# A change to a kernel

A Trainium2 kernel in raw Bass. Each change is traced through the code before it is run; then its result is given, and at the end why.

## The inputs

From the reference program:

~~~python
kernel_name = 'mk_flamingo_gated_d1_seqx_r4_0e3946'
~~~

The reference program's inputs, by name, type and shape:

~~~text
x: float32 [4, 512, 512]
ctx_2048: float32 [4, 512, 512]
g_xattn: float32 [1]
g_ffn: float32 [1]
L0_ffn_gate_w: float32 [16, 512]
L0_ffn_gate_b: float32 [16]
L0_ffn_w1: float32 [16, 352, 512]
L0_ffn_b1: float32 [16, 352]
L0_ffn_w2: float32 [16, 512, 352]
L0_ffn_b2: float32 [16, 512]
L0_ffn_w3: float32 [16, 352, 512]
L0_ffn_b3: float32 [16, 352]
L0_ffn_ws1: float32 [704, 512]
L0_ffn_bs1: float32 [704]
L0_ffn_ws2: float32 [512, 704]
L0_ffn_bs2: float32 [512]
L0_ffn_ws3: float32 [704, 512]
L0_ffn_bs3: float32 [704]
~~~

## The kernel

This version passes the check below. Parts that the changes do not touch are left out, as marked.

~~~python
from contextlib import ExitStack
import concourse.bass as bass
from concourse import mybir
F32 = mybir.dt.float32
F32R = mybir.dt.float32r
I32 = mybir.dt.int32
ALU = mybir.AluOpType
ACT = mybir.ActivationFunctionType
AX = mybir.AxisListType
P = 128
NB = 4
BT = 512
NT = BT // P
T = NB * BT
D = 512
KC = D // P
E = 16
TOP_K = 6
H = 352
HS = 704
HID = E * H + HS
CH = -(-HID // P)
W = 3 * D + 2
UNIT = 32
UPC = P // UNIT
UNITS = CH * UPC
UE = H // UNIT
STEPS = CH * NB
BODY = 2 * NB
LOOPS = (STEPS - 2) // BODY
FP8_MAX = 448.0
ACT_EPS = 1e-4
W_EPS = 1e-6
LN_EPS = 1e-5
EXP_MASK = 0x7F800000
FP8_LEAST = 2.0 ** -6
FP8_ROUND = 1.5 * 2.0 ** 20
ABSENT = -1e30
TAKEN = -3e38
T_USES = 2 * NT + 2
SC = 4
GCH = 7 + 2 * NT
X_USES = 2 * NT + 1
def build(nc, t):
    assert H % UNIT == 0 and HS % UNIT == 0 and CH % 2 == 0
    with ExitStack() as ctx:
        def sb(name, shape, dt=F32):
            return ctx.enter_context(nc.sbuf_tensor(name + "_sb", shape, dt))
        def sem(name):
            return ctx.enter_context(nc.semaphore(name))
        xT_hi = sb("xT_hi", [P, KC, T], F32R)
        xT_lo = sb("xT_lo", [P, KC, T], F32R)
# ... lines 53 to 70 left out
        ctx_v = sb("ctx_v", [P, KC * D])
# ... lines 72 to 74 left out
        ctx_s = sb("ctx_s", [P, 4, 16])
        xa = sb("xa", [P, NT, D])
        xm = sh
        xs = sb("xs", [P, 4, 16])
        a_hi, a_lo = h_hi, h_lo
        xb = sb("xb", [P, NT, D])
        stat = sb("stat", [P, 2, NT, 6])
        mv = sb("mv", [P, 2, NT, 2])
        rs = sb("rs", [P, 5, 2, NT])
# ... lines 84 to 90 left out
        cexp = nc.dram_tensor("cexp", [UNITS, T], F32).ap()
        bank = [ctx.enter_context(nc.psum_tensor(f"bank{i}", [P, 512], F32)) for i in range(8)]
        psA, psB, psY = bank[0:2], bank[2:4], bank[4:6]
        psT, psX = bank[6:8], bank[4:6]
        S = {}
        for n in ("gates_in", "x_in", "ctx_in", "set_up", "tanh_done", "gate_hi_done", "gate_lo_done",
                  "cmax", "call", "cscale", "cv", "cm", "cq", "chi", "clo",
                  "st1", "st2", "aggr", "powd", "rstd", "xn1", "xn2", "amax", "xsc", "xv", "xmg", "xq", "xdq",
                  "tp1", "tp2", "t_hi1", "t_hi2", "psT_free", "xmm", "psX_free", "gmm", "gtp", "gch", "gexp", "cwd",
                  "cwtp", "cstored", "bmm",
                  "w_in", "w_hi_done", "w_lo_done", "a_ready", "b_ready", "silu_done",
                  "sc_done", "h_done", "hi_done", "lo_done", "y_ready", "y_free", "stored"):
            S[n] = sem(n)
        SEED, SEEDED = 1, ("tp1", "tp2", "xmm", "gtp", "cwtp", "psT_free", "psX_free")
        c_in = [sem(f"c_in{b}") for b in range(NB)]
        block = ctx.enter_context(nc.Block())
        def val(k, o, per=1, extra=0):
            return k * (BODY * per) + (o * per + extra)
        @block.sync
        def _(sp):
            sp.sem_inc(S["cstored"], 16 * SEED)
            sp.dma_start(y[:, 0:NT, :], t["x"][0:BT].rearrange("(n p) d -> p n d", p=P)).then_inc(S["x_in"], 16)
            sp.dma_start(ctx_v[:].rearrange("p (c n) -> p c n", c=KC),
                         t["ctxT"][0].rearrange("(c p) n -> p c n", p=P)).then_inc(S["ctx_in"], 16)
            sp.dma_start(ident[:], t["ident"]).then_inc(S["gates_in"], 16)
            sp.dma_start(gate_raw[:], t["gate_wT"].rearrange("(c p) e -> p c e", p=P)).then_inc(S["gates_in"], 16)
            sp.dma_start(tanh_g[:, 0:1], t["g_xattn"].partition_broadcast(P)).then_inc(S["gates_in"], 16)
            sp.dma_start(tanh_g[:, 1:2], t["g_ffn"].partition_broadcast(P)).then_inc(S["gates_in"], 16)
            sp.dma_start(gate_bias[:], t["gate_b"].partition_broadcast(P)).then_inc(S["gates_in"], 16)
            sp.dma_start(bias_o[:], t["bias_o"]).then_inc(S["gates_in"], 16)
            sp.dma_start(w_raw[:], t["w_all"][0]).then_inc(S["w_in"], 16)
            x_t = t["x"].rearrange("(b n p) d -> b p n d", p=P, n=NT)
            ctx_t = t["ctxT"].rearrange("b (c p) n -> b p c n", p=P)
            ctx_dst = ctx_v[:].rearrange("p (c n) -> p c n", c=KC)
            def spread_c(b):
                sp.wait_ge(S["psT_free"], SEED + T_USES * (b + 1))
                cols = bass.ds(b * BT, BT)
                sp.dma_start(cexp[0:E * UE, cols].rearrange("(e u) n -> e u n", u=UE),
                             cwT[0:E, :].unsqueeze(1).broadcast_to([E, UE, BT])).then_inc(S["cstored"], 16)
                sp.dma_start(cexp[E * UE:UNITS, cols].rearrange("(e u) n -> e u n", e=1),
                             cwT[E:E + 1, :].unsqueeze(1).broadcast_to([1, UNITS - E * UE, BT])
                             ).then_inc(S["cstored"], 16)
            with sp.Fori(0, NB - 1) as b:
                sp.wait_ge(S["x_in"], 16 * (b + 1))
                sp.dma_start(y[:, bass.ds((b + 1) * NT, NT), :], x_t[bass.ds(b + 1, 1)].squeeze(0)
                             ).then_inc(S["x_in"], 16)
                sp.wait_ge(S["clo"], b + 1)
                sp.dma_start(ctx_dst, ctx_t[bass.ds(b + 1, 1)].squeeze(0)).then_inc(S["ctx_in"], 16)
                spread_c(b)
            spread_c(NB - 1)
            sp.wait_ge(S["cstored"], 16 * SEED + 32 * NB)
            def load_c(g, b):
                src = cexp[bass.ds(g * UPC, UPC), b * BT:(b + 1) * BT]
                sp.dma_start(c_bc[:, b, :], src.unsqueeze(1).broadcast_to([UPC, UNIT, BT])
                             ).then_inc(c_in[b], 16)
            for b in range(NB):
                load_c(0, b)
            def step(k, o):
                b, g = o % NB, k * 2 + o // NB
                sp.wait_ge(S["sc_done"], val(k, o, 1, 1))
                load_c(g + 1, b)
                if b == 2:
                    sp.wait_ge(S["w_lo_done"], g + 2)
                    sp.dma_start(w_raw[:], t["w_all"][bass.ds(g + 2, 1)].squeeze(0)).then_inc(S["w_in"], 16)
            sp.wait_ge(S["w_lo_done"], 1)
            sp.dma_start(w_raw[:], t["w_all"][1]).then_inc(S["w_in"], 16)
            step(0, 0)
            step(0, 1)
            with sp.Fori(0, LOOPS) as k:
                for o in range(2, BODY + 2):
                    step(k, o)
            for o in range(BODY * LOOPS + 2, STEPS - NB):
                sp.wait_ge(S["sc_done"], o + 1)
                load_c(o // NB + 1, o % NB)
            out_t = t["out"].rearrange("(b n p) d -> b p n d", p=P, n=NT)
            for b in range(NB):
                sp.wait_ge(S["y_free"], 2 + NT * (STEPS - NB + b + 1))
                sp.dma_start(out_t[b], y[:, b * NT:(b + 1) * NT, :]).then_inc(S["stored"], 16)
            sp.wait_ge(S["stored"], 16 * NB)
        def wait_apart(e, name, value):
            register = e.to_reg(value)
            e.wait_ge(S["set_up"], 5)
            e.wait_ge(S[name], register)
        def prep(e, name, b, n, per):
            e.wait_ge(S[name], b * per + n + (SEED if name in SEEDED else 0))
        def rounds(e, round_):
            round_(0, True, False)
            with e.Fori(1, NB) as r:
                round_(r, True, True)
            round_(NB, False, True)
        @block.gpsimd
        def _(pool):
            pool.memset(const_half[:], -0.5).then_inc(S["set_up"], 1)
            pool.memset(biased[:], ABSENT).then_inc(S["set_up"], 1)
            pool.memset(gate_hi[:].bitcast(F32), 0.0).then_inc(S["set_up"], 1)
            pool.memset(gate_lo[:].bitcast(F32), 0.0).then_inc(S["set_up"], 1)
            pool.memset(mv[:], 1.0).then_inc(S["set_up"], 1)
            pool.wait_ge(S["set_up"], 5)
            cv16 = ctx_v[:].rearrange("p (q n) -> p q n", n=P)
            def round_(r, first, second):
                wait_apart(pool, "aggr", r + 1)
                pool.tensor_scalar(rs[:, 0], mv[:, :, :, 1], LN_EPS, None, ALU.add).then_inc(S["powd"], 1)
                prep(pool, "powd", r, 1, 2)
                pool.tensor_tensor(rs[:, 1], rs[:, 0], const_half[:], ALU.pow).then_inc(S["powd"], 1)
                if not first:
                    return
                wait_apart(pool, "cmax", r + 1)
                pool.partition_all_reduce(ctx_s[:, 1, :], ctx_s[:, 0, :], P, bass.bass_isa.ReduceOp.max
                                          ).then_inc(S["call"], 1)
                prep(pool, "cscale", r, SC, SC)
                pool.tensor_tensor(cv16, cv16, ctx_s[:, 2, :].unsqueeze(2).broadcast_to([P, 16, P]), ALU.mult
                                   ).then_inc(S["cv"], 1)
                prep(pool, "xmg", r, 2, 2)
                for i in range(NT):
                    pool.tensor_tensor(xa[:, i, :], xa[:, i, :], xm[:, i, :], ALU.add).then_inc(S["xq"], 1)
                for i in range(NT):
                    prep(pool, "xq", r, i + 1, 2 * NT)
                    pool.tensor_tensor(xa[:, i, :], xa[:, i, :], xm[:, i, :], ALU.subtract).then_inc(S["xq"], 1)
                prep(pool, "cm", r, 2, 2)
                pool.tensor_tensor(ctx_v[:], ctx_v[:], ctx_m[:], ALU.add).then_inc(S["cq"], 1)
                prep(pool, "cq", r, 1, 3)
                pool.tensor_tensor(ctx_v[:], ctx_v[:], ctx_m[:], ALU.subtract).then_inc(S["cq"], 1)
                prep(pool, "cq", r, 2, 3)
                pool.tensor_tensor(cv16, cv16, ctx_s[:, 3, :].unsqueeze(2).broadcast_to([P, 16, P]), ALU.mult
                                   ).then_inc(S["cq"], 1)
            rounds(pool, round_)
            def split_lo(g, j):
                pool.wait_ge(S["w_hi_done"], 2 * g + 2)
                pool.tensor_tensor(w_lo[j][:], w_raw[:, 0:3 * D], w_hi[j][:].bitcast(F32), ALU.subtract
                                   ).then_inc(S["w_lo_done"], 1)
            def step(k, o, last=False):
                b, j = o % NB, o % 2
                pool.wait_ge(S["silu_done"], val(k, o, 1, 1))
                pool.wait_ge(c_in[b], (k * 2 + o // NB + 1) * 16)
                pool.tensor_tensor(silu[:, j, :], silu[:, j, :], c_bc[:, b, :], ALU.mult).then_inc(S["sc_done"], 1)
                if b == 2 and not last:
                    split_lo(k * 2 + o // NB + 1, (o // NB + 1) % 2)
            split_lo(0, 0)
            step(0, 0)
            step(0, 1)
            with pool.Fori(0, LOOPS) as k:
                for o in range(2, BODY + 2):
                    step(k, o)
            for o in range(BODY * LOOPS + 2, STEPS):
                step(0, o, last=o >= STEPS - NB)
        @block.scalar
        def _(act):
            def copy(out, in_):
                return nc.scalar.activation(out, in_, ACT.Copy)
            def split_hi(j):
                copy(bias_h[:, j, :], w_raw[:, 3 * D:W]).then_inc(S["w_hi_done"], 1)
                copy(w_hi[j][:], w_raw[:, 0:3 * D]).then_inc(S["w_hi_done"], 1)
            act.wait_ge(S["gates_in"], 16 * 6)
            nc.scalar.activation(tanh_g[:], tanh_g[:], ACT.Tanh).then_inc(S["tanh_done"], 1)
            act.wait_ge(S["set_up"], 5)
            copy(gate_hi[:, :, 0:E], gate_raw[:]).then_inc(S["gate_hi_done"], 1)
            act.wait_ge(S["w_in"], 16)
            split_hi(0)
            def round_(r, first, second):
                b = r - 1
                for i in range(NT if second else 0):
                    prep(act, "tp1", b, i + 1, NT)
                    act.wait_ge(S["xmm"], SEED + b * NT + max(i - 1, 0))
                    copy(a_hi[i % 2][:], psT[i % 2][:]).then_inc(S["t_hi1"], 1)
                prep(act, "rstd", r, 5, 5)
                for half, dst in ((1, xb), (0, xa)):
                    if not (second if half else first):
                        continue
                    act.wait_ge(S["tp2" if half else "tp1"], SEED + b * NT if half else SEED + r * NT)
                    for i in range(NT):
                        row = (b if half else r) * NT + i
                        nc.scalar.activation(dst[:, i, :], y[:, bass.ds(row, 1), :].squeeze(1), ACT.Identity,
                                             bias=rs[:, 4, half, i:i + 1], scale=rs[:, 3, half, i:i + 1]
                                             ).then_inc(S["xn2" if half else "xn1"], 1)
                if second:
                    for i in range(NT):
                        prep(act, "tp2", b, i + 1, NT)
                        copy(xT_hi[:, :, bass.ds(b * BT + i * P, P)],
                             psT[i % 2][:].rearrange("p (c n) -> p c n", c=KC)).then_inc(S["t_hi2"], 1)
                    prep(act, "gmm", b, 1, 1)
                    act.wait_ge(S["gtp"], SEED + b)
                    copy(score[:], psX[0][0:E, :]).then_inc(S["psX_free"], 1)
                    act.wait_ge(S["psT_free"], SEED + b * T_USES + 2 * NT + 1)
                    nc.scalar.activation(gt[:, 1], gt[:, 0], ACT.Exp).then_inc(S["gexp"], 1)
                if first:
                    for i in range(NT):
                        prep(act, "xq", r, NT + i + 1, 2 * NT)
                        for c in range(KC):
                            q = xa[:, i, c * P:(c + 1) * P]
                            nc.scalar.activation(q, q, ACT.Copy, scale=xs[:, 3, i * KC + c:i * KC + c + 1]
                                                 ).then_inc(S["xdq"], 1)
                if second:
                    prep(act, "cwtp", b, 1, 1)
                    act.wait_ge(S["cstored"], 16 * SEED + b * 32)
                    act.wait_ge(S["psX_free"], SEED + b * X_USES)
                    copy(cwT[:], psT[1][0:E + 1, :]).then_inc(S["psT_free"], 1)
                if first:
                    prep(act, "cq", r, 3, 3)
                    act.wait_ge(S["xmm"], SEED + r * NT)
                    copy(ctx_hi[:].rearrange("p c n -> p (c n)"), ctx_v[:]).then_inc(S["chi"], 1)
            rounds(act, round_)
            def step(k, o, last=False):
                b, j = o % NB, o % 2
                g = k * 2 + o // NB
                act.wait_ge(S["a_ready"], val(k, o, 1, 1))
                if o > 1:
                    act.wait_ge(S["h_done"], val(k, o, 1, -1))
                nc.scalar.activation(silu[:, j, :], psA[j][:], ACT.Silu, bias=bias_h[:, (o // NB) % 2, 0:1]
                                     ).then_inc(S["silu_done"], 1)
                if b == 1 and not last:
                    act.wait_ge(S["w_in"], g * 16 + 32)
                    if o > 1:
                        act.wait_ge(S["y_ready"], g * (NB * NT))
                    split_hi((o // NB + 1) % 2)
                act.wait_ge(S["h_done"], val(k, o, 1, 1))
                if o > 1:
                    act.wait_ge(S["y_ready"], val(k, o, NT, -NT))
                copy(h_hi[j][:], h32[:, j, :]).then_inc(S["hi_done"], 1)
            step(0, 0)
            step(0, 1)
# ... lines 311 to 316 left out
        def _(dve):
            V = nc.vector
# ... lines 319 to 325 left out
            V.tensor_copy(cw[:, :, E:E + 1], tanh_g[:, 1:2].unsqueeze(1).broadcast_to([P, NT, 1])
                          ).then_inc(S["gate_lo_done"], 1)
            def scales(s, name, b):
                prep(dve, name, b, 1, SC)
                V.reciprocal(s[:, 2, :], s[:, 1, :]).then_inc(S[name], 1)
                V.tensor_scalar(s[:, 3, :], s[:, 1, :], 1.0 / FP8_MAX, None, ALU.mult).then_inc(S[name], 1)
                prep(dve, name, b, 2, SC)
                V.tensor_scalar(s[:, 2, :], s[:, 2, :], FP8_MAX, None, ALU.mult).then_inc(S[name], 1)
                prep(dve, name, b, SC, SC)
            def magic(v, m, name, b):
                V.tensor_scalar(m[:].bitcast(I32), v[:].bitcast(I32), EXP_MASK, None, ALU.bitwise_and
                                ).then_inc(S[name], 1)
                prep(dve, name, b, 1, 2)
                V.tensor_scalar(m[:], m[:], FP8_LEAST, FP8_ROUND, ALU.max, ALU.mult).then_inc(S[name], 1)
            xa16 = xa[:].rearrange("p i (c n) -> p (i c) n", n=P)
            cv16 = ctx_v[:].rearrange("p (q n) -> p q n", n=P)
            def round_(r, first, second):
                b = r - 1
                def row(n, i):
                    return y[:, bass.ds(n * NT + i, 1), :].squeeze(1)
                def attention_lo(i):
                    prep(dve, "t_hi1", b, i + 1, NT)
                    dve.wait_ge(S["xmm"], SEED + b * NT + max(i - 1, 0))
                    V.tensor_tensor(a_lo[i % 2][:], psT[i % 2][:],
                                    a_hi[i % 2][:].bitcast(F32), ALU.subtract
                                    ).then_inc(S["psT_free"], 1)
                def residual(i):
                    prep(dve, "xmm", b, i + 1, NT)
                    V.scalar_tensor_tensor(row(b, i), psX[i % 2][:], tanh_g[:, 0:1], row(b, i), ALU.mult, ALU.add
                                           ).then_inc(S["psX_free"], 1)
                def ctx_maxima():
                    dve.wait_ge(S["ctx_in"], (r + 1) * 16)
                    V.tensor_reduce(ctx_s[:, 0, :], cv16, AX.X, ALU.max, apply_absolute_value=True
                                    ).then_inc(S["cmax"], 1)
                def x_statistics():
                    dve.wait_ge(S["x_in"], (r + 1) * 16)
                    for i in range(NT):
                        V.bn_stats(stat[:, 0, i, :], row(r, i)).then_inc(S["st1"], 1)
                if second:
                    attention_lo(0)
                    attention_lo(1)
                if first:
                    ctx_maxima()
                if second:
# ... lines 370 to 372 left out
                    attention_lo(3)
                    residual(2)
                if first:
                    x_statistics()
                if second:
                    residual(3)
                    for i in range(NT):
                        wait_apart(dve, "psX_free", SEED + b * X_USES + i + 1)
                        V.bn_stats(stat[:, 1, i, :], row(b, i)).then_inc(S["st2"], 1)
                for half, n in ((0, r), (1, b)):
                    if not (second if half else first):
                        continue
                    for i in range(NT):
                        wait_apart(dve, "st2" if half else "st1", n * NT + i + 1)
                        last = V.bn_aggr(mv[:, half, i, :], stat[:, half, i, :])
                last.then_inc(S["aggr"], 1)
                if first:
                    prep(dve, "call", r, 1, 1)
                    V.tensor_scalar(ctx_s[:, 1, :], ctx_s[:, 1, :], W_EPS, None, ALU.max).then_inc(S["cscale"], 1)
                    scales(ctx_s, "cscale", r)
                prep(dve, "powd", r, 2, 2)
                V.tensor_tensor(rs[:, 2], rs[:, 1], rs[:, 1], ALU.mult).then_inc(S["rstd"], 1)
                prep(dve, "rstd", r, 1, 5)
                V.tensor_tensor(rs[:, 2], rs[:, 2], rs[:, 0], ALU.mult).then_inc(S["rstd"], 1)
                prep(dve, "rstd", r, 2, 5)
                V.tensor_scalar(rs[:, 2], rs[:, 2], -0.5, 1.5, ALU.mult, ALU.add).then_inc(S["rstd"], 1)
                prep(dve, "rstd", r, 3, 5)
                V.tensor_tensor(rs[:, 3], rs[:, 1], rs[:, 2], ALU.mult).then_inc(S["rstd"], 1)
                prep(dve, "rstd", r, 4, 5)
                V.scalar_tensor_tensor(rs[:, 4], mv[:, :, :, 0], -1.0, rs[:, 3], ALU.mult, ALU.mult
                                       ).then_inc(S["rstd"], 1)
                def expert_lo(i):
                    prep(dve, "t_hi2", b, i + 1, NT)
                    cols = bass.ds(b * BT + i * P, P)
                    V.tensor_tensor(xT_lo[:, :, cols], psT[i % 2][:].rearrange("p (c n) -> p c n", c=KC),
                                    xT_hi[:, :, cols].bitcast(F32), ALU.subtract).then_inc(S["psT_free"], 1)
                if first:
                    prep(dve, "xn1", r, NT, NT)
                    V.tensor_reduce(xs[:, 0, :], xa16, AX.X, ALU.max, apply_absolute_value=True
                                    ).then_inc(S["amax"], 1)
                    prep(dve, "amax", r, 1, 1)
                    V.tensor_scalar(xs[:, 1, :], xs[:, 0, :], ACT_EPS, None, ALU.max).then_inc(S["xsc"], 1)
                    scales(xs, "xsc", r)
                if second:
                    expert_lo(0)
                    expert_lo(1)
                if first:
                    V.tensor_tensor(xa16, xa16, xs[:, 2, :].unsqueeze(2).broadcast_to([P, 16, P]), ALU.mult
                                    ).then_inc(S["xv"], 1)
                if second:
                    expert_lo(2)
                    expert_lo(3)
                if first:
                    prep(dve, "xv", r, 1, 1)
                    magic(xa, xm, "xmg", r)
                    prep(dve, "cv", r, 1, 1)
                    magic(ctx_v, ctx_m, "cm", r)
                if second:
                    routing(b)
                    for i in range(NT):
# ... lines 433 to 435 left out
                if first:
                    prep(dve, "chi", r, 1, 1)
                    V.tensor_tensor(ctx_lo[:].rearrange("p c n -> p (c n)"), ctx_v[:],
                                    ctx_hi[:].rearrange("p c n -> p (c n)").bitcast(F32), ALU.subtract
                                    ).then_inc(S["clo"], 1)
            def routing(b):
                prep(dve, "gtp", b, 1, 1)
                ps = psT[0][:, 0:NT * E].rearrange("p (i e) -> p i e", e=E)
                V.tensor_reduce(g1[:, 0, :], ps, AX.X, ALU.max).then_inc(S["gch"], 1)
                prep(dve, "gch", b, 1, GCH)
                V.tensor_tensor(gt[:, 0], ps, g1[:, 0, :].unsqueeze(2).broadcast_to([P, NT, E]), ALU.subtract
                                ).then_inc(S["psT_free"], 1)
                prep(dve, "gexp", b, 1, 1)
                V.tensor_reduce(g1[:, 1, :], gt[:, 1], AX.X, ALU.add).then_inc(S["gch"], 1)
                prep(dve, "gch", b, 2, GCH)
                V.reciprocal(g1[:, 2, :], g1[:, 1, :]).then_inc(S["gch"], 1)
# ... lines 452 to 455 left out
                V.tensor_tensor(biased[:, 0, :, 0:E], gt[:, 2], gate_bias[:].unsqueeze(1).broadcast_to([P, NT, E]),
                                ALU.add).then_inc(S["gch"], 1)
                wait_apart(dve, "gch", b * GCH + 5)
                for i in range(NT):
                    V.max(top8[:, i, :], biased[:, 0, i, 0:E]).then_inc(S["gch"], 1)
                prep(dve, "gch", b, 5 + NT, GCH)
                V.memset(top8[:, :, TOP_K:8], ABSENT).then_inc(S["gch"], 1)
# ... lines 463 to 469 left out
                prep(dve, "gch", b, 7 + 2 * NT, GCH)
                dve.wait_ge(S["cwtp"], SEED + b)
                V.tensor_scalar(cw[:, :, 0:E], gt[:, 0], tanh_g[:, 1:2], None, ALU.mult).then_inc(S["cwd"], 1)
            rounds(dve, round_)
            dve.wait_ge(S["psX_free"], SEED + X_USES * NB)
            dve.nop().then_inc(S["y_free"], 2)
            def add_out(k, o, i):
                dve.wait_ge(S["y_ready"], val(k, o, NT, -NT + i + 1))
                q = ((o - 1) % NB) * NT + i
                V.tensor_tensor(y[:, q, :], psY[i % 2][:], y[:, q, :], ALU.add).then_inc(S["y_free"], 1)
            def step(k, o):
                j = o % 2
# ... lines 482 to 488 left out
                V.scalar_tensor_tensor(h32[:, j, :], psB[j][:], bias_h[:, (o // NB) % 2, 1:2],
                                       silu[:, j, :], ALU.add, ALU.mult).then_inc(S["h_done"], 1)
                if o > 0:
                    add_out(k, o, 2)
# ... lines 493 to 507 left out
        def _(pe):
            def three(out, a_hi, a_lo, b_hi, b_lo, start, stop):
                nc.tensor.matmul(out, a_hi, b_hi, start=start, stop=False)
                nc.tensor.matmul(out, a_hi, b_lo, start=False, stop=False)
                return nc.tensor.matmul(out, a_lo, b_hi, start=False, stop=stop)
            pe.wait_ge(S["gates_in"], 16 * 6)
            pe.wait_ge(S["gate_lo_done"], 2)
            def round_(r, first, second):
                if not second:
                    return
                b = r - 1
                def t_free(n):
                    pe.wait_ge(S["psT_free"], SEED + b * T_USES + max(n - 1, 0))
                def x_free(n):
                    pe.wait_ge(S["psX_free"], SEED + b * X_USES + max(n - 1, 0))
                def transposes(i, src, name, per, signal, use):
                    prep(pe, name, b, per * (i + 1), per * NT)
                    t_free(use)
                    for c in range(KC):
                        last = nc.tensor.transpose(psT[i % 2][:, c * P:(c + 1) * P],
                                                   src[:, i, c * P:(c + 1) * P], ident[:])
                    last.then_inc(S[signal], 1)
                def attend(i):
                    prep(pe, "psT_free", b, i + 1, T_USES)
                    prep(pe, "clo", b, 1, 1)
                    x_free(i)
                    for c in range(KC):
                        last = three(psX[i % 2][:], a_hi[i % 2][:, c * P:(c + 1) * P], a_lo[i % 2][:, c * P:(c + 1) * P], ctx_hi[:, c, :],
                                     ctx_lo[:, c, :], c == 0, c == KC - 1)
                    last.then_inc(S["xmm"], 1)
                for i in range(NT):
                    transposes(i, xa, "xdq", KC, "tp1", i)
                    if i:
                        attend(i - 1)
                attend(NT - 1)
                for i in range(NT):
                    transposes(i, xb, "xn2", 1, "tp2", NT + i)
                pe.wait_ge(S["psT_free"], SEED + b * T_USES + 2 * NT)
                x_free(NT)
                cols = bass.ds(b * BT, BT)
                for c in range(KC):
                    last = three(psX[0][:], gate_hi[:, c, :], gate_lo[:, c, :], xT_hi[:, c, cols],
                                 xT_lo[:, c, cols], c == 0, c == KC - 1)
                last.then_inc(S["gmm"], 1)
                wait_apart(pe, "psX_free", SEED + b * X_USES + NT + 1)
                for i in range(NT):
                    last = nc.tensor.transpose(psT[0][:, i * E:(i + 1) * E], score[:, i * P:(i + 1) * P],
                                               ident[0:E, 0:E])
                last.then_inc(S["gtp"], 1)
                prep(pe, "cwd", b, 1, 1)
                for i in range(NT):
                    last = nc.tensor.transpose(psT[1][0:E + 1, i * P:(i + 1) * P], cw[:, i, :], ident[:])
                last.then_inc(S["cwtp"], 1)
                prep(pe, "psT_free", b, T_USES, T_USES)
                for i in range(NT):
                    x_free(NT + 1 + i)
                    nc.tensor.matmul(psX[(i + 1) % 2][:], cwT[:, i * P:(i + 1) * P], bias_o[:], start=True,
                                     stop=True).then_inc(S["bmm"], 1)
            rounds(pe, round_)
            def up(k, o, which):
                j, w, b = o % 2, (o // NB) % 2, o % NB
                out = (psA, psB)[which][j]
                if o > 1:
                    pe.wait_ge(S["h_done" if which else "silu_done"], val(k, o, 1, -1))
                for c in range(KC):
                    cols = slice(which * D + c * P, which * D + (c + 1) * P)
                    tok = slice(b * BT, (b + 1) * BT)
                    last = three(out[:], w_hi[w][:, cols], w_lo[w][:, cols], xT_hi[:, c, tok], xT_lo[:, c, tok],
                                 c == 0, c == KC - 1)
                last.then_inc(S["b_ready" if which else "a_ready"], 1)
            def down(k, o, i):
                j, w = (o - 1) % 2, ((o - 1) // NB) % 2
                pe.wait_ge(S["y_free"], val(k, o, NT, -NT + i + 1))
                tok = slice(i * P, (i + 1) * P)
                last = three(psY[i % 2][:], h_hi[j][:, tok], h_lo[j][:, tok], w_hi[w][:, 2 * D:3 * D],
                             w_lo[w][:, 2 * D:3 * D], True, True)
                return last
            def step(k, o):
                if o % NB == 0:
                    pe.wait_ge(S["w_lo_done"], k * 2 + o // NB + 1)
                up(k, o, 0)
                if o > 0:
                    pe.wait_ge(S["lo_done"], val(k, o))
                    down(k, o, 0).then_inc(S["y_ready"], 1)
                    down(k, o, 1).then_inc(S["y_ready"], 1)
                up(k, o, 1)
                if o > 0:
                    down(k, o, 2).then_inc(S["y_ready"], 1)
                    down(k, o, 3).then_inc(S["y_ready"], 1)
# ... lines 597 to 601 left out
            for o in range(BODY * LOOPS + 2, STEPS):
                step(0, o)
            pe.wait_ge(S["lo_done"], STEPS)
            for i in range(NT):
                down(0, STEPS, i).then_inc(S["y_ready"], 1)
_OUT = (NB, BT, D)
def kernel(x, ctx_2048, g_xattn, g_ffn, L0_ffn_gate_w, L0_ffn_gate_b, L0_ffn_w1, L0_ffn_b1, L0_ffn_w2, L0_ffn_b2,
# ... lines 609 to 612 left out
    def rows(experts, shared):
        a = np.concatenate([np.asarray(experts).reshape(E * H, -1), np.asarray(shared).reshape(HS, -1)])
        return np.concatenate([a, np.zeros((CH * P - HID, a.shape[1]), a.dtype)])
    def up(w):
        return w.reshape(CH, P, KC, P).transpose(0, 3, 2, 1).reshape(CH, P, D)
# ... lines 618 to 633 left out
    t = {n: nc.dram_tensor(n, a.shape, mybir.dt.from_np(a.dtype), kind="ExternalInput").ap()
         for n, a in arrays.items()}
    t["out"] = nc.dram_tensor("out", (T, D), F32, kind="ExternalOutput").ap()
# ... lines 637 to 640 left out
~~~

## The check

Each version is built for the chip and then run in the instruction-level simulator with its race detector on. The run must end, and the outputs must be finite and agree with the reference within bounds. A version can fail by a data race, a semaphore race, a deadlock, NaN or inf, wrong values, a read of memory that it has not written, or a refusal by the build. The simulator fills memory that was never written with NaN and refuses most reads of bytes that still belong to an earlier tile.

## Change 1, to the kernel above

~~~diff
--- before.py
+++ after.py
@@ -94,7 +94,7 @@
         psT, psX = bank[6:8], bank[4:6]
         S = {}
         for n in ("gates_in", "x_in", "ctx_in", "set_up", "tanh_done", "gate_hi_done", "gate_lo_done",
-                  "cmax", "call", "cscale", "cv", "cm", "cq", "chi", "clo",
+                  "cmax", "call", "cscale", "cv", "cm", "cq", "cdq", "chi", "clo",
                   "st1", "st2", "aggr", "powd", "rstd", "xn1", "xn2", "amax", "xsc", "xv", "xmg", "xq", "xdq",
                   "tp1", "tp2", "t_hi1", "t_hi2", "psT_free", "xmm", "psX_free", "gmm", "gtp", "gch", "gexp", "cwd",
                   "cwtp", "cstored", "bmm",
@@ -130,10 +130,10 @@
                 sp.dma_start(cexp[E * UE:UNITS, cols].rearrange("(e u) n -> e u n", e=1),
                              cwT[E:E + 1, :].unsqueeze(1).broadcast_to([1, UNITS - E * UE, BT])
                              ).then_inc(S["cstored"], 16)
+            for b in range(1, NB):
+                sp.wait_ge(S["x_in"], 16 * b)
+                sp.dma_start(y[:, b * NT:(b + 1) * NT, :], x_t[b]).then_inc(S["x_in"], 16)
             with sp.Fori(0, NB - 1) as b:
-                sp.wait_ge(S["x_in"], 16 * (b + 1))
-                sp.dma_start(y[:, bass.ds((b + 1) * NT, NT), :], x_t[bass.ds(b + 1, 1)].squeeze(0)
-                             ).then_inc(S["x_in"], 16)
                 sp.wait_ge(S["clo"], b + 1)
                 sp.dma_start(ctx_dst, ctx_t[bass.ds(b + 1, 1)].squeeze(0)).then_inc(S["ctx_in"], 16)
                 spread_c(b)
@@ -174,10 +174,11 @@
         def prep(e, name, b, n, per):
             e.wait_ge(S[name], b * per + n + (SEED if name in SEEDED else 0))
         def rounds(e, round_):
-            round_(0, True, False)
-            with e.Fori(1, NB) as r:
-                round_(r, True, True)
-            round_(NB, False, True)
+            round_(0, True, False, True)
+            with e.Fori(1, NB - 1) as r:
+                round_(r, True, True, True)
+            round_(NB - 1, True, True, False)
+            round_(NB, False, True, False)
         @block.gpsimd
         def _(pool):
             pool.memset(const_half[:], -0.5).then_inc(S["set_up"], 1)
@@ -186,33 +187,31 @@
             pool.memset(gate_lo[:].bitcast(F32), 0.0).then_inc(S["set_up"], 1)
             pool.memset(mv[:], 1.0).then_inc(S["set_up"], 1)
             pool.wait_ge(S["set_up"], 5)
-            cv16 = ctx_v[:].rearrange("p (q n) -> p q n", n=P)
-            def round_(r, first, second):
+            def power(r):
                 wait_apart(pool, "aggr", r + 1)
                 pool.tensor_scalar(rs[:, 0], mv[:, :, :, 1], LN_EPS, None, ALU.add).then_inc(S["powd"], 1)
                 prep(pool, "powd", r, 1, 2)
                 pool.tensor_tensor(rs[:, 1], rs[:, 0], const_half[:], ALU.pow).then_inc(S["powd"], 1)
+            def round_(r, first, second, after):
+                if first:
+                    wait_apart(pool, "cmax", r + 1)
+                    pool.partition_all_reduce(ctx_s[:, 1, :], ctx_s[:, 0, :], P, bass.bass_isa.ReduceOp.max
+                                              ).then_inc(S["call"], 1)
+                power(r + 1)
                 if not first:
                     return
-                wait_apart(pool, "cmax", r + 1)
-                pool.partition_all_reduce(ctx_s[:, 1, :], ctx_s[:, 0, :], P, bass.bass_isa.ReduceOp.max
-                                          ).then_inc(S["call"], 1)
-                prep(pool, "cscale", r, SC, SC)
-                pool.tensor_tensor(cv16, cv16, ctx_s[:, 2, :].unsqueeze(2).broadcast_to([P, 16, P]), ALU.mult
-                                   ).then_inc(S["cv"], 1)
                 prep(pool, "xmg", r, 2, 2)
-                for i in range(NT):
-                    pool.tensor_tensor(xa[:, i, :], xa[:, i, :], xm[:, i, :], ALU.add).then_inc(S["xq"], 1)
-                for i in range(NT):
-                    prep(pool, "xq", r, i + 1, 2 * NT)
-                    pool.tensor_tensor(xa[:, i, :], xa[:, i, :], xm[:, i, :], ALU.subtract).then_inc(S["xq"], 1)
+                for i in range(0, NT, 2):
+                    for k, op in ((0, ALU.add), (2, ALU.subtract)):
+                        for j in (i, i + 1):
+                            if k:
+                                prep(pool, "xq", r, 2 * i + j - i + 1, 2 * NT)
+                            pool.tensor_tensor(xa[:, j, :], xa[:, j, :], xm[:, j, :], op).then_inc(S["xq"], 1)
                 prep(pool, "cm", r, 2, 2)
                 pool.tensor_tensor(ctx_v[:], ctx_v[:], ctx_m[:], ALU.add).then_inc(S["cq"], 1)
-                prep(pool, "cq", r, 1, 3)
+                prep(pool, "cq", r, 1, 2)
                 pool.tensor_tensor(ctx_v[:], ctx_v[:], ctx_m[:], ALU.subtract).then_inc(S["cq"], 1)
-                prep(pool, "cq", r, 2, 3)
-                pool.tensor_tensor(cv16, cv16, ctx_s[:, 3, :].unsqueeze(2).broadcast_to([P, 16, P]), ALU.mult
-                                   ).then_inc(S["cq"], 1)
+            power(0)
             rounds(pool, round_)
             def split_lo(g, j):
                 pool.wait_ge(S["w_hi_done"], 2 * g + 2)
@@ -246,23 +245,35 @@
             copy(gate_hi[:, :, 0:E], gate_raw[:]).then_inc(S["gate_hi_done"], 1)
             act.wait_ge(S["w_in"], 16)
             split_hi(0)
-            def round_(r, first, second):
+            def blockwise(x, scale, q):
+                for c in q:
+                    v = x[:, c * P:(c + 1) * P]
+                    last = nc.scalar.activation(v, v, ACT.Copy, scale=scale[:, c:c + 1])
+                return last
+            xa_flat = xa[:].rearrange("p i d -> p (i d)")
+            def normalise(dst, n, half, i):
+                nc.scalar.activation(dst[:, i, :], y[:, bass.ds(n * NT + i, 1), :].squeeze(1), ACT.Identity,
+                                     bias=rs[:, 4, half, i:i + 1], scale=rs[:, 3, half, i:i + 1]
+                                     ).then_inc(S["xn2" if half else "xn1"], 1)
+            def round_(r, first, second, after):
                 b = r - 1
-                for i in range(NT if second else 0):
-                    prep(act, "tp1", b, i + 1, NT)
-                    act.wait_ge(S["xmm"], SEED + b * NT + max(i - 1, 0))
-                    copy(a_hi[i % 2][:], psT[i % 2][:]).then_inc(S["t_hi1"], 1)
-                prep(act, "rstd", r, 5, 5)
-                for half, dst in ((1, xb), (0, xa)):
-                    if not (second if half else first):
-                        continue
-                    act.wait_ge(S["tp2" if half else "tp1"], SEED + b * NT if half else SEED + r * NT)
+                if first:
+                    prep(act, "rstd", r, 5, 5)
+                for i in range(NT):
+                    if second:
+                        prep(act, "tp1", b, i + 1, NT)
+                        act.wait_ge(S["xmm"], SEED + b * NT + max(i - 1, 0))
+                        copy(a_hi[i % 2][:], psT[i % 2][:]).then_inc(S["t_hi1"], 1)
+                    if first:
+                        normalise(xa, r, 0, i)
+                if first:
+                    prep(act, "cscale", r, SC, SC)
+                    blockwise(ctx_v, ctx_s[:, 2, :], range(16)).then_inc(S["cv"], 1)
+                if second:
+                    prep(act, "rstd", r + 1, 5, 5)
+                    act.wait_ge(S["tp2"], SEED + b * NT)
                     for i in range(NT):
-                        row = (b if half else r) * NT + i
-                        nc.scalar.activation(dst[:, i, :], y[:, bass.ds(row, 1), :].squeeze(1), ACT.Identity,
-                                             bias=rs[:, 4, half, i:i + 1], scale=rs[:, 3, half, i:i + 1]
-                                             ).then_inc(S["xn2" if half else "xn1"], 1)
-                if second:
+                        normalise(xb, b, 1, i)
                     for i in range(NT):
                         prep(act, "tp2", b, i + 1, NT)
                         copy(xT_hi[:, :, bass.ds(b * BT + i * P, P)],
@@ -274,18 +285,17 @@
                     nc.scalar.activation(gt[:, 1], gt[:, 0], ACT.Exp).then_inc(S["gexp"], 1)
                 if first:
                     for i in range(NT):
-                        prep(act, "xq", r, NT + i + 1, 2 * NT)
-                        for c in range(KC):
-                            q = xa[:, i, c * P:(c + 1) * P]
-                            nc.scalar.activation(q, q, ACT.Copy, scale=xs[:, 3, i * KC + c:i * KC + c + 1]
-                                                 ).then_inc(S["xdq"], 1)
+                        prep(act, "xq", r, 4 * (i // 2) + 3 + i % 2, 2 * NT)
+                        blockwise(xa_flat, xs[:, 3, :], range(i * KC, (i + 1) * KC)).then_inc(S["xdq"], 1)
                 if second:
                     prep(act, "cwtp", b, 1, 1)
                     act.wait_ge(S["cstored"], 16 * SEED + b * 32)
                     act.wait_ge(S["psX_free"], SEED + b * X_USES)
                     copy(cwT[:], psT[1][0:E + 1, :]).then_inc(S["psT_free"], 1)
                 if first:
-                    prep(act, "cq", r, 3, 3)
+                    prep(act, "cq", r, 2, 2)
+                    blockwise(ctx_v, ctx_s[:, 3, :], range(16)).then_inc(S["cdq"], 1)
+                    prep(act, "cdq", r, 1, 1)
                     act.wait_ge(S["xmm"], SEED + r * NT)
                     copy(ctx_hi[:].rearrange("p c n -> p (c n)"), ctx_v[:]).then_inc(S["chi"], 1)
             rounds(act, round_)
@@ -339,10 +349,32 @@
                 V.tensor_scalar(m[:], m[:], FP8_LEAST, FP8_ROUND, ALU.max, ALU.mult).then_inc(S[name], 1)
             xa16 = xa[:].rearrange("p i (c n) -> p (i c) n", n=P)
             cv16 = ctx_v[:].rearrange("p (q n) -> p q n", n=P)
-            def round_(r, first, second):
+            def row(n, i):
+                return y[:, bass.ds(n * NT + i, 1), :].squeeze(1)
+            def x_statistics(n):
+                dve.wait_ge(S["x_in"], (n + 1) * 16)
+                for i in range(NT):
+                    V.bn_stats(stat[:, 0, i, :], row(n, i)).then_inc(S["st1"], 1)
+            def aggregate(r, first, second):
+                for half, n in ((0, r), (1, r - 2)):
+                    for i in range(NT if (second if half else first) else 0):
+                        wait_apart(dve, "st2" if half else "st1", n * NT + i + 1)
+                        last = V.bn_aggr(mv[:, half, i, :], stat[:, half, i, :])
+                last.then_inc(S["aggr"], 1)
+            def deviation(r):
+                prep(dve, "powd", r, 2, 2)
+                V.tensor_tensor(rs[:, 2], rs[:, 1], rs[:, 1], ALU.mult).then_inc(S["rstd"], 1)
+                prep(dve, "rstd", r, 1, 5)
+                V.tensor_tensor(rs[:, 2], rs[:, 2], rs[:, 0], ALU.mult).then_inc(S["rstd"], 1)
+                prep(dve, "rstd", r, 2, 5)
+                V.tensor_scalar(rs[:, 2], rs[:, 2], -0.5, 1.5, ALU.mult, ALU.add).then_inc(S["rstd"], 1)
+                prep(dve, "rstd", r, 3, 5)
+                V.tensor_tensor(rs[:, 3], rs[:, 1], rs[:, 2], ALU.mult).then_inc(S["rstd"], 1)
+                prep(dve, "rstd", r, 4, 5)
+                V.scalar_tensor_tensor(rs[:, 4], mv[:, :, :, 0], -1.0, rs[:, 3], ALU.mult, ALU.mult
+                                       ).then_inc(S["rstd"], 1)
+            def round_(r, first, second, after):
                 b = r - 1
-                def row(n, i):
-                    return y[:, bass.ds(n * NT + i, 1), :].squeeze(1)
                 def attention_lo(i):
                     prep(dve, "t_hi1", b, i + 1, NT)
                     dve.wait_ge(S["xmm"], SEED + b * NT + max(i - 1, 0))
@@ -357,10 +389,6 @@
                     dve.wait_ge(S["ctx_in"], (r + 1) * 16)
                     V.tensor_reduce(ctx_s[:, 0, :], cv16, AX.X, ALU.max, apply_absolute_value=True
                                     ).then_inc(S["cmax"], 1)
-                def x_statistics():
-                    dve.wait_ge(S["x_in"], (r + 1) * 16)
-                    for i in range(NT):
-                        V.bn_stats(stat[:, 0, i, :], row(r, i)).then_inc(S["st1"], 1)
                 if second:
                     attention_lo(0)
                     attention_lo(1)
@@ -373,39 +401,17 @@
                     attention_lo(3)
                     residual(2)
                 if first:
-                    x_statistics()
+                    prep(dve, "call", r, 1, 1)
+                    V.tensor_scalar(ctx_s[:, 1, :], ctx_s[:, 1, :], W_EPS, None, ALU.max).then_inc(S["cscale"], 1)
+                    scales(ctx_s, "cscale", r)
+                if after:
+                    x_statistics(r + 1)
                 if second:
                     residual(3)
                     for i in range(NT):
                         wait_apart(dve, "psX_free", SEED + b * X_USES + i + 1)
                         V.bn_stats(stat[:, 1, i, :], row(b, i)).then_inc(S["st2"], 1)
-                for half, n in ((0, r), (1, b)):
-                    if not (second if half else first):
-                        continue
-                    for i in range(NT):
-                        wait_apart(dve, "st2" if half else "st1", n * NT + i + 1)
-                        last = V.bn_aggr(mv[:, half, i, :], stat[:, half, i, :])
-                last.then_inc(S["aggr"], 1)
-                if first:
-                    prep(dve, "call", r, 1, 1)
-                    V.tensor_scalar(ctx_s[:, 1, :], ctx_s[:, 1, :], W_EPS, None, ALU.max).then_inc(S["cscale"], 1)
-                    scales(ctx_s, "cscale", r)
-                prep(dve, "powd", r, 2, 2)
-                V.tensor_tensor(rs[:, 2], rs[:, 1], rs[:, 1], ALU.mult).then_inc(S["rstd"], 1)
-                prep(dve, "rstd", r, 1, 5)
-                V.tensor_tensor(rs[:, 2], rs[:, 2], rs[:, 0], ALU.mult).then_inc(S["rstd"], 1)
-                prep(dve, "rstd", r, 2, 5)
-                V.tensor_scalar(rs[:, 2], rs[:, 2], -0.5, 1.5, ALU.mult, ALU.add).then_inc(S["rstd"], 1)
-                prep(dve, "rstd", r, 3, 5)
-                V.tensor_tensor(rs[:, 3], rs[:, 1], rs[:, 2], ALU.mult).then_inc(S["rstd"], 1)
-                prep(dve, "rstd", r, 4, 5)
-                V.scalar_tensor_tensor(rs[:, 4], mv[:, :, :, 0], -1.0, rs[:, 3], ALU.mult, ALU.mult
-                                       ).then_inc(S["rstd"], 1)
-                def expert_lo(i):
-                    prep(dve, "t_hi2", b, i + 1, NT)
-                    cols = bass.ds(b * BT + i * P, P)
-                    V.tensor_tensor(xT_lo[:, :, cols], psT[i % 2][:].rearrange("p (c n) -> p c n", c=KC),
-                                    xT_hi[:, :, cols].bitcast(F32), ALU.subtract).then_inc(S["psT_free"], 1)
+                aggregate(r + 1, after, second)
                 if first:
                     prep(dve, "xn1", r, NT, NT)
                     V.tensor_reduce(xs[:, 0, :], xa16, AX.X, ALU.max, apply_absolute_value=True
@@ -413,18 +419,21 @@
                     prep(dve, "amax", r, 1, 1)
                     V.tensor_scalar(xs[:, 1, :], xs[:, 0, :], ACT_EPS, None, ALU.max).then_inc(S["xsc"], 1)
                     scales(xs, "xsc", r)
-                if second:
-                    expert_lo(0)
-                    expert_lo(1)
+                deviation(r + 1)
                 if first:
                     V.tensor_tensor(xa16, xa16, xs[:, 2, :].unsqueeze(2).broadcast_to([P, 16, P]), ALU.mult
                                     ).then_inc(S["xv"], 1)
-                if second:
-                    expert_lo(2)
-                    expert_lo(3)
-                if first:
                     prep(dve, "xv", r, 1, 1)
                     magic(xa, xm, "xmg", r)
+                def expert_lo(i):
+                    prep(dve, "t_hi2", b, i + 1, NT)
+                    cols = bass.ds(b * BT + i * P, P)
+                    V.tensor_tensor(xT_lo[:, :, cols], psT[i % 2][:].rearrange("p (c n) -> p c n", c=KC),
+                                    xT_hi[:, :, cols].bitcast(F32), ALU.subtract).then_inc(S["psT_free"], 1)
+                if second:
+                    for i in range(NT):
+                        expert_lo(i)
+                if first:
                     prep(dve, "cv", r, 1, 1)
                     magic(ctx_v, ctx_m, "cm", r)
                 if second:
@@ -470,6 +479,9 @@
                 prep(dve, "gch", b, 7 + 2 * NT, GCH)
                 dve.wait_ge(S["cwtp"], SEED + b)
                 V.tensor_scalar(cw[:, :, 0:E], gt[:, 0], tanh_g[:, 1:2], None, ALU.mult).then_inc(S["cwd"], 1)
+            x_statistics(0)
+            aggregate(0, True, False)
+            deviation(0)
             rounds(dve, round_)
             dve.wait_ge(S["psX_free"], SEED + X_USES * NB)
             dve.nop().then_inc(S["y_free"], 2)
@@ -512,7 +524,7 @@
                 return nc.tensor.matmul(out, a_lo, b_hi, start=False, stop=stop)
             pe.wait_ge(S["gates_in"], 16 * 6)
             pe.wait_ge(S["gate_lo_done"], 2)
-            def round_(r, first, second):
+            def round_(r, first, second, after):
                 if not second:
                     return
                 b = r - 1
@@ -520,8 +532,8 @@
                     pe.wait_ge(S["psT_free"], SEED + b * T_USES + max(n - 1, 0))
                 def x_free(n):
                     pe.wait_ge(S["psX_free"], SEED + b * X_USES + max(n - 1, 0))
-                def transposes(i, src, name, per, signal, use):
-                    prep(pe, name, b, per * (i + 1), per * NT)
+                def transposes(i, src, name, signal, use):
+                    prep(pe, name, b, i + 1, NT)
                     t_free(use)
                     for c in range(KC):
                         last = nc.tensor.transpose(psT[i % 2][:, c * P:(c + 1) * P],
@@ -536,12 +548,12 @@
                                      ctx_lo[:, c, :], c == 0, c == KC - 1)
                     last.then_inc(S["xmm"], 1)
                 for i in range(NT):
-                    transposes(i, xa, "xdq", KC, "tp1", i)
+                    transposes(i, xa, "xdq", "tp1", i)
                     if i:
                         attend(i - 1)
                 attend(NT - 1)
                 for i in range(NT):
-                    transposes(i, xb, "xn2", 1, "tp2", NT + i)
+                    transposes(i, xb, "xn2", "tp2", NT + i)
                 pe.wait_ge(S["psT_free"], SEED + b * T_USES + 2 * NT)
                 x_free(NT)
                 cols = bass.ds(b * BT, BT)
~~~

### Trace

1. Hunks in order.
   - Names: semaphore `cdq` is added.
   - SP: the `x_in` loads of `y` blocks 1..3 move out of the Fori into a Python loop ahead of it.
   - `rounds`: now round 0, Fori r=1,2, round 3, round 4, with a flag `after`.
   - Pool: `power(r)` runs one round ahead, both `ctx_v` multiplies go, `xq` is paired, and `cq` is 2 per round.
   - ACT: `blockwise` on `ctx_v` and `xa`, `normalise` interleaved with the `a_hi` copies, and `xdq` is 1 per tile.
   - DVE: `x_statistics`, `aggregate` and `deviation` run one ahead. The `cscale` chain is earlier, and `expert_lo` comes after `magic(xa)`. A prologue for index 0 is added.
   - PE: `xdq` counts are NT per round.

2. SP. For b=1,2,3 the wait is `x_in >= 16*b`, then the load goes to block b, so only one such load is in flight and `x_in` ends at 64. `x_t` is defined before the loop. The move matters: DVE in round r now needs block r+1, that is `x_in >= 16(r+2)`. In round 1 that is block 2. The old Fori would have issued it only after `spread_c(0)`, which itself waits for round 1. The new loop depends on no engine, so this cycle does not exist.

3. Does `aggr` count right? The prologue gives 1. Round r calls `aggregate(r + 1, after, second)`, one increment, for r=0..4, total 6. Pool waits for 1 in `power(0)` and for r+2 in `power(r+1)`, at most 6. Half 1 uses n=(r+1)-2=b, so its `st2` wait is b*NT+i+1, matching the `bn_stats` just issued. Half 0 uses n=r+1 with `after`: rounds 0,1,2 cover blocks 1,2,3. Rounds 3 and 4 have `after` False but `second` True, so `last` is always bound.

4. `powd` reaches 12 over indices 0..5 and `rstd` reaches 30. ACT in round 4 waits for `rstd` 5*5+5=30, which `deviation(5)` supplies. In round 0 it waits for 5, from `deviation(0)`. The first `deviation` reads half 1 of `mv`, set to 1.0 by the Pool memset; `aggregate` waits for `set_up` 5 through `wait_apart`, so half 1 is written and finite.

5. Could `deviation(r+1)` overwrite `rs[:, 3]` or `rs[:, 4]` while ACT still reads them?
   - Half 0, index r, is read by four `normalise(xa, ...)`; DVE passes `prep(dve, "xn1", r, NT, NT)` before `deviation(r + 1)`.
   - In round 4 there is no such wait, but the last `xa` normalise was in round 3 and was waited for there.
   - Half 1, index r, is read by ACT in round r-1 for `xb`. DVE in round r-1 waited for `t_hi2`, which follows `tp2` and hence `xn2` on PE.
   Both readers are finished.

6. `rs[:, 0]` and `rs[:, 1]`: Pool's `power(r+1)` writes after `aggr >= r+2`. That increment is issued after `deviation(r)`, whose readers of both slots passed through `rstd` counts 2 and 4. `mv`: `aggregate(r+1)` follows DVE's `powd` wait for index r, so Pool's read has ended. The last DVE read of `mv` precedes the `bn_stats` whose `st1` or `st2` increment DVE waits for in `aggregate(r+1)` before it writes. `stat[:, 0]` is read by the older aggregate, whose `aggr` increment precedes `powd` and so DVE's wait in `deviation(r)`, before the new statistics write it.

7. The removed wait `tp1 >= SEED + r*NT` before writing `xa`. With second true, tile i is now written after `prep(act, "tp1", b, i + 1, NT)`. In round 1, i=0 the value is SEED+1, the transpose of tile 0 alone, and only `xa[:, 0]` is written. For i=3 it is SEED+4. PE transposes tile 1 while ACT writes tile 0, on different bytes. Round 0 has no earlier reader.

8. `ctx_v` on ACT. `cscale` 4 per round follows `call`, `cmax` and `ctx_in`, so data and scale are present. Sixteen activations cover columns 0..2047, and `cv` fires on the last. The Trainium skill's PSUM page says the ScalarE queue is strict FIFO and that engine-attached updates fire at completion, so the last implies the earlier ones. DVE then waits for `cv` r+1 and writes `ctx_m`; Pool waits for `cm` 2r+2, adds, waits for `cq` 2r+1, subtracts, giving 2r+2. ACT waits for exactly 2r+2, rescales, waits for `cdq` r+1, then copies to `ctx_hi`. That same-engine read is guarded. The DMA overwriting `ctx_v` waits for `clo`, downstream of `chi`.

9. Scale tables. `ctx_s[:, 3]` for r is written after `chi` of r-1, which follows ACT's `cdq`. `ctx_s[:, 2]` is rewritten after `cv` of r-1. `xs[:, 3]` is rewritten after `t_hi1`, downstream of `tp1` and `xdq`. The operands are [P,1] fp32 SBUF slices, legal on ACT.

10. Paired `xq`, by hand: adds for tiles 0,1 give 1,2; the subtractions wait for 1,2 and give 3,4. Adds for tiles 2,3 give 5,6; the subtractions wait for 2*2+0+1=5 and 6, giving 7,8. ACT waits for 3,4,7,8 by `4 * (i // 2) + 3 + i % 2`. PE waits for `xdq` 4b+i+1, and ACT increments once per tile after four blocks. Reuse of `xm` by `magic(xa)` in round r is after `xn1`, which is after `tp1` of the previous tiles and so after all `xq`.

11. Deadlock walk, round 1.
    - ACT needs `rstd` 10, made in round 0 after `xn1` 4 and `powd` 4. Pool's `power(1)` comes after `all_reduce` and needs `aggr` 2, which DVE gives before its `xn1` wait.
    - ACT then makes `a_hi` and `xa` tiles; PE attends with `clo` 1; DVE does `attention_lo` and residuals, then waits for `call` 2, for which Pool needs only `cmax` 2 and the end of its round 0.
    - ACT waits for `cscale` 8, makes `cv`, waits for `rstd` 15. DVE reaches that after `aggr` 3 and `xn1` 8, none of which needs `cv`.
    - ACT writes `xb`; DVE finishes `magic(xa)` and then serves `expert_lo`. It waits for `cv` only later, already signalled. ACT's `xdq` waits for `xq`, from `xmg`, also earlier. Routing, `cwT`, `cq` and `chi` close in order.
    Rounds 3 and 4 drop only the next-block statistics, so nothing waits for a fifth block.

12. PSUM. `psT` is still handed over tp -> ACT -> DVE -> `psT_free`; the `expert_lo` calls keep their sequence. `psT_free` still totals 4+4+1+1=10 per round. `psX` handling is unchanged. ACT's reads of `y` block r never meet `residual`, which writes block b; the `xb` read of block b follows `st2` and `rstd`. The later bias addition follows `gmm` and hence `t_hi2`.

13. Left-out lines: DVE setup, residual 0 and 1, part of routing, the declarations of `sh` and `ctx_m`, and the end of the kernel function, among others, are unseen. One more semaphore stays under the 256 on the core, of which some are reserved. Extra registers from `to_reg` in the unrolled round 3 remain a small unknown.

14. Weighing. No uncovered access or count was found. The riskiest new access is DVE's rewriting of `rs` in `deviation(r + 1)` while ACT uses the older index, closed by `prep(dve, "xn1", r, NT, NT)` and, for half 1, by `prep(dve, "t_hi2", b, i + 1, NT)`. The forecast is a pass.

Verdict before the run: it passes the check (chance of passing: 87 in 100).

### Result

The version passed the check.

## Why change 1 passed

A near version deadlocked:

~~~text
DeadlockException: Deadlock detected!
simulate(): machine quiescent with 6 timeline(s) still parked — deadlock:
  Core 0: ACT waits for DVE, DVE waits for SP, SP waits for ACT.
  The program has branches, so an instruction said to be still to come may never run.
  Core 0: ACT is stuck at I-640 (EventSemaphore, just before kernel.py:255): rstd (Sem120) is 10 and must be >= 15. DVE I-1378 (TensorTensor, kernel.py:366) would add 1, but comes 46 instructions after I-3488, where DVE is stuck; 14 more instructions would add to it.
[cut]
~~~

From that version to this one:

~~~diff
--- before.py
+++ after.py
@@ -131,8 +131,8 @@
                              cwT[E:E + 1, :].unsqueeze(1).broadcast_to([1, UNITS - E * UE, BT])
                              ).then_inc(S["cstored"], 16)
+            for b in range(1, NB):
+                sp.wait_ge(S["x_in"], 16 * b)
+                sp.dma_start(y[:, b * NT:(b + 1) * NT, :], x_t[b]).then_inc(S["x_in"], 16)
             with sp.Fori(0, NB - 1) as b:
-                sp.wait_ge(S["x_in"], 16 * (b + 1))
-                sp.dma_start(y[:, bass.ds((b + 1) * NT, NT), :], x_t[bass.ds(b + 1, 1)].squeeze(0)
-                             ).then_inc(S["x_in"], 16)
                 sp.wait_ge(S["clo"], b + 1)
                 sp.dma_start(ctx_dst, ctx_t[bass.ds(b + 1, 1)].squeeze(0)).then_inc(S["ctx_in"], 16)
~~~

The change runs block statistics one round ahead: in round 1 `x_statistics(r + 1)` waits for `x_in` 48, that is `y` block 2. The easiest break is the SP queue.

In the near version the loads stand inside `with sp.Fori(0, NB - 1) as b:`. The load of block 2 is in trip 1, behind `spread_c(0)`, whose wait is `psT_free` 1 + 10 = 11. The last of those increments is ACT's `copy(cwT[:], ...)` of round 1. Before that copy ACT stands at `prep(act, "rstd", r + 1, 5, 5)`, value 15, and DVE adds those five in `deviation(2)`, after the statistics it cannot start.

The message gives this cycle: ACT waits for DVE, DVE for SP, SP for ACT, with `rstd` 10 and 15 required. It does not print the semaphores at which DVE and SP stand; `x_in` and `psT_free` follow from the code.

The passing version issues blocks 1 to 3 first, each behind only `sp.wait_ge(S["x_in"], 16 * b)`, so no load of `y` needs ACT. Before change 1 the in-loop load was safe, because round r needed only block r. The deciding rule comes from the code: SP meets its waits in program order, and a load behind one cannot feed work that must be done before that wait is satisfied.

On a chip. No chip run of this version is shown, and a pass in the simulator leaves that open.

The trace in hindsight. Step 2 decided it: it placed the old load of block 2 after `spread_c(0)` and saw that this waits for round 1. Step 11 supplied the other half, `rstd` 15 behind `aggr` 3. Step 14 ranked the `rs` rewrite as riskiest, while the near run broke at the load order.

One side remark is false. Step 11: "Rounds 3 and 4 drop only the next-block statistics". Only round 3 does; round 4 is `round_(NB, False, True, False)` and drops all `first` work too. Its conclusion, that nothing waits for a fifth block, stands.

Recounted and right: `aggr` 6, `powd` 12, `rstd` 30, `psT_free` 10 per round, `xq` 3, 4, 7, 8. The pass settles the register doubt of step 13 for the build. Step 12's ten `psT_free` increments include the call `attention_lo(2)`, which must stand in the left-out lines; `T_USES = 2 * NT + 2` agrees with that count.

To carry over. When a consumer is moved one round ahead, find the queue that issues its load and check that no wait before that load needs work the consumer's engine does later.
